# A change to a kernel

A Trainium2 kernel in raw Bass. Each change is traced through the code before it is run; then its result is given, and at the end why.

## The inputs

From the reference program:

~~~python
kernel_name = 'mk_xattn_ffn_d1_seqx_r4_dd53a2'
~~~

The reference program's inputs, by name, type and shape:

~~~text
x: float32 [16, 100, 256]
ctx_1024: float32 [16, 361, 256]
L0_xattn_q_w: float32 [256, 256]
L0_xattn_q_b: float32 [256]
L0_xattn_k_w: float32 [256, 256]
L0_xattn_k_b: float32 [256]
L0_xattn_v_w: float32 [256, 256]
L0_xattn_v_b: float32 [256]
L0_xattn_o_w: float32 [256, 256]
L0_xattn_o_b: float32 [256]
L0_ffn_router_w: float32 [8, 256]
L0_ffn_gate_w: float32 [8, 1024, 256]
L0_ffn_up_w: float32 [8, 1024, 256]
L0_ffn_down_w: float32 [8, 256, 1024]
~~~

## The kernel

This version passes the check below. Parts that the changes do not touch are left out, as marked.

~~~python
from contextlib import ExitStack
import numpy as np
import concourse.bass as bass
from concourse import mybir
F32 = mybir.dt.float32
BF16 = mybir.dt.bfloat16
I32 = mybir.dt.int32
U32 = mybir.dt.uint32
ALU = mybir.AluOpType
ACT = mybir.ActivationFunctionType
AX = mybir.AxisListType
B, S, D = 16, 100, 256
H, DH, WINDOW = 16, 16, 64
E, FF, TOPK = 8, 1024, 2
EPS = 1e-5
TOK = B * S
P = 128
DC = D // P
HC = H // DC
FC = FF // P
NPAIR = B // 2
PT = 2 * S
QH = 4
NQ = 2 * H // QH
TILE = 128
MAXT = -(-TOK // TILE)
REGION = MAXT * TILE + TILE
RW = D + 1
MAXTILES = TOPK * TOK // TILE + E
NEG = -1e30
HF = FC // 2
C_ID, C_TRI, C_ONE, C_MASK = 0, 128, 256, 384
# ... lines 33 to 39 left out
C_ALL = C_LT + (E + 1) * E
def shape_constants():
# ... lines 42 to 45 left out
    c[:, C_ONE:C_ONE + P] = 1
# ... lines 47 to 54 left out
    for n, (t, scale) in enumerate(((cos, DH ** -0.5), (sin, DH ** -0.5), (cos, 1), (sin, 1))):
# ... lines 56 to 63 left out
    rows = np.zeros((P, B + 1), np.int32)
    rows[:, :B] = np.arange(B)[None, :] * S + p[:, None]
    rows[:, B] = TOK + p
    return c, rows
def build(nc, x, ctxT, wT, bT, brow, rwT, ffw, consts, rownum, out):
    ctx = ExitStack()
    with ctx:
        def sb(name, shape, dt=F32):
            return ctx.enter_context(nc.sbuf_tensor(name, shape, dt))
        def bank(name):
            return ctx.enter_context(nc.psum_tensor(name, [P, 512], F32))
        def sem(name):
            return ctx.enter_context(nc.semaphore(name))
        slots = nc.dram_tensor("slots", (E * REGION, RW), F32, kind="Internal").ap()
        cst = sb("cst", [P, C_ALL])
        rows_sb = sb("rows_sb", [P, B + 1], I32)
        ident = cst[:, C_ID:C_ID + P]
        ident_bf = sb("ident_bf", [P, P], BF16)
        tri_bf = sb("tri_bf", [P, P], BF16)
        ones_bf = sb("ones_bf", [P, P], BF16)
        mask_bf = sb("mask_bf", [P, QH, S], BF16)
        attw = sb("attw", [P, 4, DC, D])
        attb = sb("attb", [P, 2, DC])
        biasrow = sb("biasrow", [S, 2, D])
        rw_sb = sb("rw_sb", [P, DC, E])
        eps_exp = sb("eps_exp", [P, 2])
        x_all = sb("x_all", [S, B, D])
        ctx_all = sb("ctx_all", [P, DC, TOK])
        stats = sb("stats", [S, 2, 6])
        mv = sb("mv", [S, 2, 2])
        ve = sb("ve", [S, 2])
        rstd = sb("rstd", [S, 2])
        xn = sb("xn", [S, 2, D])
        xnT = sb("xnT", [P, DC, PT])
        proj = sb("proj", [P, 2, DC * 2, S])
        swap = sb("swap", [P, 2, DC * 2, S])
        krot = sb("krot", [P, DC * 2, S])
        qrot = sb("qrot", [P, 2, DC * 2, S])
# ... lines 102 to 108 stand in the diff
        probsT = sb("probsT", [S, 2, QH, S])
        rdenT = sb("rdenT", [P, DC, S])
        ev0 = sb("ev0", [P, DC, S])
        ev1 = sb("ev1", [P, DC, S])
        att = sb("att", [P, 2, DC, S])
        stats2 = sb("stats2", [S, 2, 6])
        mv2 = sb("mv2", [S, 2, 2])
        ve2 = sb("ve2", [S, 2])
        rstd2 = sb("rstd2", [S, 2])
# ... lines 118 to 132 stand in the diff
        place = sb("place", [S, 2, E])
        placed = sb("placed", [S, TOPK * 2, E])
        dest = sb("dest", [S, TOPK * 2])
        desti = sb("desti", [S, 2, TOPK * 2], U32)
        wacc = sb("wacc", [S, E])
        credit = sb("credit", [1, 8])
        cnt = sb("cnt", [P, E])
        cnt1 = sb("cnt1", [P, E])
        crec = sb("crec", [P, E])
        meanw = sb("meanw", [P, E])
        taili = sb("taili", [P, E], U32)
        tailrow = sb("tailrow", [P, RW])
# ... lines 145 to 149 left out
        first = sb("first", [1, E + 1], I32)
        wbuf = sb("wbuf", [P, 2, 3 * DC * FF])
        xin = sb("xin", [TILE, RW])
        idnext = sb("idnext", [TILE, 1], I32)
        idnow = sb("idnow", [TILE, 1], I32)
# ... lines 155 to 157 left out
        y_sb = sb("y_sb", [TILE, D])
        b_small = bank("b_small")
        b_proj = bank("b_proj")
        b_o = bank("b_o")
        b_s = [bank(f"b_s{n}") for n in range(3)]
        b_pt = bank("b_pt")
        b_pv = bank("b_pv")
        b_gate = [b_s[0], b_s[1]]
        b_up = [b_s[2], b_pt]
# ... lines 167 to 169 left out
        def wpart(par):
            w = wbuf[:, par]
            n = DC * FF
            return (w[:, 0:n].rearrange("p (c f) -> p c f", c=DC),
                    w[:, n:2 * n].rearrange("p (c f) -> p c f", c=DC),
                    w[:, 2 * n:3 * n].rearrange("p (f d) -> p f d", d=D))
# ... lines 176 to 184 left out
        s_var = sem("s_var")
        s_rstd = sem("s_rstd")
        s_xn = sem("s_xn")
# ... lines 188 to 199 left out
        s_max = sem("s_max")
        s_p = sem("s_p")
        s_pT = sem("s_pT")
        s_pTc = sem("s_pTc")
        s_pv = sem("s_pv")
        s_rx = sem("s_rx")
        s_rT = sem("s_rT")
# ... lines 207 to 212 stand in the diff
        s_rstd2 = sem("s_rstd2")
        s_xr = sem("s_xr")
        s_x2T = sem("s_x2T")
        s_x2Tc = sem("s_x2Tc")
        s_lg = sem("s_lg")
        s_lgc = sem("s_lgc")
        s_dl = sem("s_dl")
        s_et = sem("s_et")
        s_ch = sem("s_ch")
        s_rk = sem("s_rk")
        s_rkc = sem("s_rkc")
        s_dest = sem("s_dest")
# ... lines 225 to 230 stand in the diff
        s_ew = [sem(f"s_ew{i}") for i in range(2)]
        s_in = sem("s_in")
        s_xt = sem("s_xt")
        s_xtc = sem("s_xtc")
        s_id = sem("s_id")
        s_gate = sem("s_gate")
        s_up = sem("s_up")
        s_act = sem("s_act")
        s_h = sem("s_h")
        s_down = sem("s_down")
        s_y = sem("s_y")
        s_add = sem("s_add")
        s_idnow = sem("s_idnow")
        block = ctx.enter_context(nc.Block())
        pairs = range(NPAIR)
# ... lines 246 to 248 left out
        def _(sp):
            sp.dma_start(cst[:, :], consts).then_inc(s_cst, 16)
            sp.dma_start(x_all[:, 0:2, :], x[0:2].rearrange("b s d -> s b d")).then_inc(s_x[0], 16)
            sp.dma_start(ctx_all[:, :, tokens(0)], ctxT[:, :, tokens(0)]).then_inc(s_ctx[0], 16)
            sp.dma_start(x_all[:, 2:B, :], x[2:B].rearrange("b s d -> s b d")).then_inc(s_x[1], 16)
            sp.dma_start(ctx_all[:, :, PT:TOK], ctxT[:, :, PT:TOK]).then_inc(s_ctx[1], 16)
            sp.wait_ge(s_zero, 2)
            sp.dma_start(out[TOK:TOK + P, :], tailrow[:, 0:D]).then_inc(s_out, 16)
            def key_blocks(i):
                sp.wait_ge(s_krot, i + 1)
                if i >= 2:
                    sp.wait_ge(s_s, NQ * (i - 1))
# ... lines 261 to 266 left out
            def store_x2(i):
                sp.wait_ge(s_x2, i + 1)
                sp.dma_start(out[tokens(i), :].rearrange("(b s) d -> s b d", b=2),
                             x_all[:, 2 * i:2 * i + 2, :]).then_inc(s_out, 16)
            sp.wait_ge(s_zero, 3)
            key_blocks(0)
            for i in pairs:
                if i + 1 < NPAIR:
# ... lines 275 to 277 left out
            store_x2(NPAIR - 1)
            sp.wait_ge(s_first, 1)
            for q in s_scat:
                sp.wait_ge(q, 16 * TOPK * 2 * (NPAIR // 2))
            for e in range(E):
# ... lines 283 to 285 left out
                with sp.Fori(lo, hi) as t:
                    sp.wait_ge(s_xt, t + 1)
                    sp.wait_ge(s_id, t + 1)
                    row = nc.s_assert_within(e * REGION + (t - lo) * TILE, 0, E * REGION - TILE)
                    sp.dma_start(xin[:, :], slots[bass.ds(row, TILE), :]).then_inc(s_in, 16)
            total = sp.value_load(first[0:1, E:E + 1], min_val=1, max_val=MAXTILES)
            sp.wait_ge(s_xt, total + 1)
            sp.wait_ge(s_id, total + 1)
            sp.dma_start(xin[:, :], slots[0:TILE, :]).then_inc(s_in, 16)
            added = sp.to_reg(16 * total)
            sp.wait_ge(s_out, 16 * (NPAIR + 1))
            sp.wait_ge(s_add, added)
        @block.tensor
        def _(pe):
            def quad(n):
                return n // (H // QH), n % (H // QH)
            def scores(i, n):
                N = NQ * i + n
                b, s = quad(n)
                c = s * QH // HC
                h = s * QH % HC
# ... lines 307 to 309 left out
                if N >= 3:
                    pe.wait_ge(s_p, N - 2)
                o = b_s[N % 3][0:S, 0:QH * S]
                pe.matmul(o, ident_bf[0:S, 0:S], mask_bf[0:S].rearrange("p h s -> p (h s)"),
                          start=True, stop=False)
                pe.matmul(o, qrot[:, i % 2, 2 * c + b, :],
                          kblk[:, i % 2, c, h:h + QH, b * S:(b + 1) * S],
                          start=False, stop=True).then_inc(s_s, 1)
            def probs_transpose(N):
# ... lines 319 to 325 stand in the diff
                b, s = quad(n)
                c = s * QH // HC
                pe.wait_ge(s_pTc, N + 1)
                if n == 0:
                    pe.wait_ge(s_vc, i + 1)
                if s == 0 and 2 * i + b:
                    pe.wait_ge(s_att, 2 * i + b)
                for g in range(QH // 2):
                    j = (s * QH % HC) // 2 + g
                    m = pe.matmul(b_pv[32 * j:32 * j + 32, c * PT:(c + 1) * PT],
                                  v_sb[:, i % 2, b, c * P + 32 * j:c * P + 32 * j + 32],
                                  probsT[:, N % 2, 2 * g:2 * g + 2, :],
                                  start=True, stop=True)
                m.then_inc(s_pv, 1)
            def xn_transpose(i):
                pe.wait_ge(s_xn, i + 1)
                small_free()
                for b in range(2):
                    for c in range(DC):
                        m = pe.transpose(b_small[:, (2 * c + b) * S:(2 * c + b + 1) * S],
                                         xn[:, b, c * P:(c + 1) * P], ident[0:S, 0:S])
                m.then_inc(s_xnT, 1)
                small_use(s_xnTc, i + 1)
            last_small = []
            def small_free():
                if last_small:
                    pe.wait_ge(*last_small[0])
# ... lines 353 to 373 left out
            def v_project(i):
                pe.wait_ge(s_qc, i + 1)
                for b in range(2):
                    for k in range(DC):
                        t = i * PT + b * S
                        m = pe.matmul(b_proj[0:S, b * D:(b + 1) * D], ctx_all[:, k, t:t + S], wv[:, k, :],
                                      start=(k == 0), stop=(k == DC - 1))
                m.then_inc(s_v, 1)
            def den_transpose(r):
                pe.wait_ge(s_rx, r + 1)
                small_free()
                for c in range(DC):
                    m = pe.transpose(b_small[:, c * S:(c + 1) * S],
                                     rdenx[:, c * HC:(c + 1) * HC, :].rearrange("p h d -> p (h d)"),
                                     ident[0:S, 0:S])
                m.then_inc(s_rT, 1)
                small_use(s_rTc, r + 1)
            def o_project(r):
                i, b = divmod(r, 2)
                pe.wait_ge(s_att, r + 1)
                if b == 0 and i:
                    pe.wait_ge(s_x2, i)
                for k in range(DC):
                    m = pe.matmul(b_o[0:S, b * D:(b + 1) * D], att[:, b, k, :], wo[:, k, :],
                                  start=(k == 0), stop=(k == DC - 1))
                m.then_inc(s_o, 1)
            def x2_transpose(i):
                pe.wait_ge(s_xr, i + 1)
                small_free()
                for b in range(2):
                    for c in range(DC):
                        m = pe.transpose(b_small[:, (2 * b + c) * S:(2 * b + c + 1) * S],
                                         xrow[:, i % 2, b, c * P:(c + 1) * P], ident[0:S, 0:S])
                m.then_inc(s_x2T, 1)
                small_use(s_x2Tc, i + 1)
            def route_logits(i):
                pe.wait_ge(s_x2Tc, i + 1)
                for b in range(2):
                    for c in range(DC):
                        m = pe.matmul(b_small[0:S, b * E:(b + 1) * E], xn2T[:, b, c, :], rw_sb[:, c, :],
                                      start=(c == 0), stop=(c == DC - 1))
                m.then_inc(s_lg, 1)
                small_use(s_lgc, i + 1)
            def ranks(i):
                pe.wait_ge(s_ch, i + 1)
                small_free()
                o = b_small[0:S, 0:2 * E]
                pe.matmul(o, tri_bf[0:S, 0:S], chosen[:, :, :].rearrange("p b e -> p (b e)"),
                          start=True, stop=False)
                pe.matmul(o, ones_bf[0:S, 0:S], before[:, 0:2, :].rearrange("p b e -> p (b e)"),
                          start=False, stop=True).then_inc(s_rk, 1)
# ... lines 425 to 467 stand in the diff
                    m = pe.transpose(b_xt[:, c * TILE:(c + 1) * TILE], xin[:, c * P:(c + 1) * P], ident)
                m.then_inc(s_xt, 1)
            pe.wait_ge(s_first, 1)
            tile_transpose(0)
            with pe.Fori(0, E // 2) as ep:
                for par in range(2):
                    gate, up, down = wpart(par)
# ... lines 475 to 477 left out
                    loaded = pe.to_reg(16 * (ep + 1))
                    pe.wait_ge(s_first, 1)
                    pe.wait_ge(s_ew[par], loaded)
                    with pe.Fori(lo, hi) as t:
# ... lines 482 to 491 left out
                        for half in range(2):
                            pe.wait_ge(s_h, 2 * t + half + 2)
                            if half == 0:
                                pe.wait_ge(s_y, t + 1)
                            for f in range(half * HF, (half + 1) * HF):
                                m = pe.matmul(b_y[:, 0:D], hT[:, f, :], down[:, f, :],
                                              start=(f == 0), stop=(f == FC - 1))
                            if half == 0:
                                m.then_inc(s_down, 1)
                                tile_transpose(t + 1)
                            else:
                                m.then_inc(s_down, 1)
        @block.scalar
        def _(act_e):
# ... lines 506 to 510 left out
            a.dma_start(biasrow[:, :, :], brow).then_inc(s_x[0], 16)
# ... lines 512 to 515 left out
            def evac_proj(i, which, ready, done):
                a.wait_ge(ready, i + 1)
                if i >= 1:
                    a.wait_ge(s_krot if which else s_qrot, i)
                for c in range(DC):
                    m = nc.scalar.activation(proj[:, which, 2 * c:2 * c + 2, :],
                                             b_proj[:, c * PT:(c + 1) * PT].rearrange("p (b s) -> p b s", b=2),
# ... lines 523 to 547 stand in the diff
                        nc.scalar.copy(probsT[:, M % 2].rearrange("p h s -> p (h s)"),
# ... lines 549 to 555 stand in the diff
                        nc.scalar.copy(xnT[:, :, :].rearrange("p c t -> p (c t)"),
# ... lines 557 to 588 stand in the diff
                    hi = expert_silu(e)
                    a.wait_ge(s_down, 2 * hi + 1)
                    a.dma_start(wbuf[:, par], ffw[bass.ds(e + 2, 1)].rearrange("e p n -> (e p) n")
                                ).then_inc(s_ew[par], 16)
            for e in range(E - 2, E):
                expert_silu(e)
        @block.vector
        def _(v):
            V = nc.vector
            links = [0]
            def link(ins):
                links[0] += 1
                ins.then_inc(dve, 1)
                v.wait_ge(dve, links[0])
            def bc(ap, shape):
                return ap.to_broadcast(shape)
            v.wait_ge(s_cst, 16)
            V.tensor_copy(ident_bf[:, :], cst[:, C_ID:C_ID + P]).then_inc(s_setup, 1)
            V.tensor_copy(tri_bf[:, :], cst[:, C_TRI:C_TRI + P]).then_inc(s_setup, 1)
            V.tensor_copy(ones_bf[:, :], cst[:, C_ONE:C_ONE + P]).then_inc(s_setup, 1)
# ... lines 609 to 616 stand in the diff
                    links[0] += 1
                v.wait_ge(dve, links[0])
                for b in range(2):
                    ins = V.bn_aggr(m[:, b, :], st[:, b, :])
                ins.then_inc(done, 1)
            def xn_stats(i):
                v.wait_ge(s_x[min(i, 1)], 16 if i else 64)
                norm_stats(x_all[:, 2 * i:2 * i + 2, :], stats, mv, s_var)
            def xn_write(i):
                v.wait_ge(s_rstd, i + 1)
                if i:
                    v.wait_ge(s_xnT, i)
                for b in range(2):
                    ins = V.tensor_scalar(xn[:, b, :], x_all[:, 2 * i + b, :], mv[:, b, 0:1], rstd[:, b:b + 1],
                                          ALU.subtract, ALU.mult)
                ins.then_inc(s_xn, 1)
            rope = cst[:, C_ROPE:C_ROPE + 4 * S].rearrange("p (t s) -> p t s", t=4)
            def rotate(i, which, ready, o, done):
                v.wait_ge(ready, i + 1)
                src, sw = proj[:, which], swap[:, which]
                link(V.stream_shuffle(sw, src, [p ^ (DH // 2) for p in range(32)]))
                V.tensor_tensor(src, src, bc(rope[:, 2 * which:2 * which + 1, :], [P, 2 * DC, S]), ALU.mult)
                link(V.tensor_tensor(sw, sw, bc(rope[:, 2 * which + 1:2 * which + 2, :], [P, 2 * DC, S]), ALU.mult))
                V.tensor_tensor(o, src, sw, ALU.add).then_inc(done, 1)
# ... lines 641 to 644 left out
            def q_rotate(i):
                if i >= 2:
                    v.wait_ge(s_s, NQ * (i - 1))
                rotate(i, 0, s_qc, qrot[:, i % 2], s_qrot)
            def v_write(i):
                v.wait_ge(s_v, i + 1)
                if i >= 2:
                    v.wait_ge(s_pv, NQ * (i - 1))
                V.tensor_tensor(v_sb[:, i % 2], b_proj[0:S, 0:2 * D].rearrange("p (b d) -> p b d", b=2),
                                bc(biasrow[:, 0:1, :], [S, 2, D]), ALU.add).then_inc(s_vc, 1)
            def den(r):
                v.wait_ge(s_p, 4 * r + 4)
                link(V.reciprocal(rden[:, r % 2, :], psums[:, r % 2, :]))
                if r:
                    v.wait_ge(s_rT, r)
                V.tensor_copy(rdenx[:, :, :], bc(rden[:, r % 2, :].unsqueeze(2), [S, H, DH])).then_inc(s_rx, 1)
            def attend(r):
                b = r % 2
                v.wait_ge(s_pv, 4 * r + 4)
                v.wait_ge(s_rTc, r + 1)
                pv = b_pv[:, 0:DC * PT].rearrange("p (c h s) -> p c h s", c=DC, h=2)
                V.scalar_tensor_tensor(out=ev0[:, :, :], in0=pv[:, :, 0, :], scalar=cst[:, C_PAR:C_PAR + 1],
                                       in1=rdenT[:, :, :], op0=ALU.mult, op1=ALU.mult)
                link(V.scalar_tensor_tensor(out=ev1[:, :, :], in0=pv[:, :, 1, :],
                                            scalar=cst[:, C_PAR + 1:C_PAR + 2],
                                            in1=rdenT[:, :, :], op0=ALU.mult, op1=ALU.mult))
                if r >= 2:
                    v.wait_ge(s_o, r - 1)
                V.tensor_tensor(att[:, b], ev0[:, :, :], ev1[:, :, :], ALU.add).then_inc(s_att, 1)
# ... lines 674 to 680 stand in the diff
                norm_stats(xs, stats2, mv2, s_var2)
            def rows_write(i):
                v.wait_ge(s_rstd2, i + 1)
                if i >= 2:
                    v.wait_ge(s_scat[i % 2], 16 * TOPK * 2 * (i // 2))
                for b in range(2):
                    V.tensor_copy(xrow[:, i % 2, b, D:RW].bitcast(I32), rows_sb[0:S, 2 * i + b:2 * i + b + 1])
                    ins = V.tensor_scalar(xrow[:, i % 2, b, 0:D], x_all[:, 2 * i + b, :], mv2[:, b, 0:1],
                                          rstd2[:, b:b + 1], ALU.subtract, ALU.mult)
                ins.then_inc(s_xr, 1)
            def choose(i):
                v.wait_ge(s_lg, i + 1)
# ... lines 693 to 732 stand in the diff
                link(V.tensor_reduce(dest[:, :], placed[:, :, :], AX.X, ALU.add))
# ... lines 734 to 741 stand in the diff
                        v.wait_ge(s_s, N + 1)
                        if N >= 4:
                            v.wait_ge(s_p, N - 3)
                        V.tensor_reduce(negmax[:, N % 4, :],
# ... lines 746 to 778 stand in the diff
            link(V.tensor_tensor(over[:, :, :], bc(cnt[0:1, :].unsqueeze(2), [1, E, MAXT - 1]),
                                 cst[0:1, C_THR:C_LT].rearrange("p (e j) -> p e j", e=E), ALU.is_gt))
            link(V.tensor_reduce(ntile[:, :], over[:, :, :], AX.X, ALU.add))
            link(V.tensor_scalar(ntile1[:, :], ntile[:, :], 1.0, None, ALU.add))
            link(V.tensor_tensor(upto[:, :, :], bc(ntile1[:, :].unsqueeze(1), [1, E + 1, E]),
                                 cst[0:1, C_LT:C_ALL].rearrange("p (j e) -> p j e", e=E), ALU.mult))
            link(V.tensor_reduce(first_f[:, :], upto[:, :, :], AX.X, ALU.add))
# ... lines 786 to 792 stand in the diff
                V.tensor_copy(xT[:, :, :].rearrange("p c t -> p (c t)"), b_xt[:, 0:DC * TILE]).then_inc(s_xtc, 1)
            copy_xt(0)
            with v.Fori(0, E) as e:
                lo = v.value_load(first[0:1, bass.ds(e, 1)], min_val=0, max_val=MAXTILES)
                hi = v.value_load(first[0:1, bass.ds(e + 1, 1)], min_val=0, max_val=MAXTILES)
                with v.Fori(lo, hi) as t:
                    for half in range(2):
                        v.wait_ge(s_up, 2 * t + half + 1)
                        v.wait_ge(s_act, 2 * t + half + 1)
                        v.wait_ge(s_down, 2 * t + 1)
                        V.tensor_tensor(hT[:, half * HF:(half + 1) * HF, :].rearrange("p f t -> p (f t)"),
                                        b_up[half][:, :], act[:, half].rearrange("p f t -> p (f t)"),
# ... lines 805 to 811 stand in the diff
        def _(g):
            G = nc.gpsimd
            G.memset(tailrow[:, :], 0.0).then_inc(s_zero, 1)
            G.memset(eps_exp[:, :], -0.5).then_inc(s_zero, 1)
            G.memset(kblk[:, :, :, :, :].rearrange("p a c h t -> p (a c h t)"), 0.0).then_inc(s_zero, 1)
            ps = [0]
            def inverse_deviation(i, var, m, v_e, o, done, used):
                g.wait_ge(var, i + 1)
                if i:
                    g.wait_ge(used, i)
                G.tensor_scalar(v_e[:, :], m[:, :, 1], EPS, None, ALU.add).then_inc(pool_self, 1)
                ps[0] += 1
                g.wait_ge(pool_self, ps[0])
                G.tensor_tensor(o[:, :], v_e[:, :], eps_exp[0:S, :], ALU.pow).then_inc(done, 1)
            def scatter(i):
                g.wait_ge(s_dest, i + 1)
                for k in range(TOPK):
                    for b in range(2):
                        c = 2 * k + b
                        G.indirect_dma_start(slots, bass.IndirectOffsetOnAxis(desti[:, i % 2, c:c + 1], 0),
                                             xrow[:, i % 2, b, :], None).then_inc(s_scat[i % 2], 16)
# ... lines 833 to 843 stand in the diff
            g.wait_ge(pool_self, ps[0])
            g.wait_ge(s_tail, 1)
# ... lines 846 to 870 stand in the diff
                g.wait_ge(s_first, 1)
                g.wait_ge(s_add, added)
def kernel(**inputs):
    import concourse.bacc as _bacc
    from concourse.bass_utils import run_bass_kernel_spmd as _run
    def arr(n):
# ... lines 877 to 885 left out
    brow = np.ascontiguousarray(np.broadcast_to(np.stack([arr(f"L0_xattn_{n}_b") for n in "vo"]), (S, 2, D)))
# ... lines 887 to 894 left out
    out = nc.dram_tensor("out_0", (TOK + P, D), F32, kind="ExternalOutput").ap()
    build(nc, *args, out)
    r = _run(nc, [{f"in_{k}": a for k, a in host.items()}], core_ids=[0])
    return r.results[0]["out_0"][:TOK].reshape(B, S, D)
~~~

## The check

Each version is built for the chip and then run in the instruction-level simulator with its race detector on. The run must end, and the outputs must be finite and agree with the reference within bounds. A version can fail by a data race, a semaphore race, a deadlock, NaN or inf, wrong values, a read of memory that it has not written, or a refusal by the build. The simulator fills memory that was never written with NaN and refuses most reads of bytes that still belong to an earlier tile.

## Change 1, to the kernel above

~~~diff
--- before.py
+++ after.py
@@ -102,7 +102,7 @@
         kblk = sb("kblk", [P, 2, DC, HC, PT])
         v_sb = sb("v_sb", [S, 2, 2, D])
         negmax = sb("negmax", [S, 4, QH])
-        probs = sb("probs", [S, 2, QH, S])
+        probs = sb("probs", [S, 3, QH, S])
         psums = sb("psums", [S, 2, H])
         rden = sb("rden", [S, 2, H])
         rdenx = sb("rdenx", [S, H, DH])
@@ -118,15 +118,15 @@
         xrow = sb("xrow", [S, 2, 2, RW])
         xn2T = sb("xn2T", [P, 2, DC, S])
         logits = sb("logits", [S, 2, E])
-        top = sb("top", [S, 2, E])
+        top = sb("top", [S, NPAIR, 2, E])
         topi = sb("topi", [S, 2, E], U32)
         choice = sb("choice", [S, TOPK, 2])
-        sel = sb("sel", [S, 2, TOPK * 2, E])
-        delta = sb("delta", [S, TOPK, 2])
-        etop = sb("etop", [S, TOPK, 2])
-        esum = sb("esum", [S, 2])
-        erec = sb("erec", [S, 2])
-        wtop = sb("wtop", [S, TOPK, 2])
+        sel = sb("sel", [S, NPAIR, TOPK * 2, E])
+        delta = sb("delta", [S, TOPK, B])
+        etop = sb("etop", [S, TOPK, B])
+        esum = sb("esum", [S, B])
+        erec = sb("erec", [S, B])
+        wtop = sb("wtop", [S, TOPK, B])
         wsel = sb("wsel", [S, NPAIR, TOPK * 2, E])
         chosen = sb("chosen", [S, 2, E], BF16)
         before = sb("before", [S, 3, E], BF16)
@@ -207,6 +207,7 @@
         s_rTc = sem("s_rTc")
         s_att = sem("s_att")
         s_o = sem("s_o")
+        s_xob = sem("s_xob")
         s_x2 = sem("s_x2")
         s_out = sem("s_out")
         s_var2 = sem("s_var2")
@@ -225,6 +226,7 @@
         s_scat = [sem(f"s_scat{i}") for i in range(2)]
         s_wacc = sem("s_wacc")
         s_cnt = sem("s_cnt")
+        s_wsum = sem("s_wsum")
         s_tail = sem("s_tail")
         s_tails = [sem(f"s_tails{e}") for e in range(E)]
         s_first = sem("s_first")
@@ -319,7 +321,7 @@
                 pe.wait_ge(s_p, N + 1)
                 pe.wait_ge(s_pTc, N)if N else None
                 for h in range(QH):
-                    m = pe.transpose(b_pt[0:S, h * S:(h + 1) * S], probs[:, N % 2, h, :], ident[0:S, 0:S])
+                    m = pe.transpose(b_pt[0:S, h * S:(h + 1) * S], probs[:, N % 3, h, :], ident[0:S, 0:S])
                 m.then_inc(s_pT, 1)
             def values(N):
                 i, n = divmod(N, NQ)
@@ -425,43 +427,45 @@
                 small_use(s_rkc, i + 1)
             pe.wait_ge(s_cst, 16)
             pe.wait_ge(s_setup, 4)
-            for i in range(-1, NPAIR + 1):
-                cur, nxt, prv = 0 <= i < NPAIR, i + 1 < NPAIR, 0 <= i - 1
+            for i in range(-1, NPAIR + 2):
+                cur, nxt, prv, old = 0 <= i < NPAIR, i + 1 < NPAIR, 0 <= i - 1 < NPAIR, 0 <= i - 2
                 for n in range(NQ):
                     N = NQ * i + n
                     if cur:
                         scores(i, n)
-                    if 0 <= N - 1 < NQ * NPAIR:
-                        probs_transpose(N - 1)
+                    if 0 <= N - 2 < NQ * NPAIR:
+                        probs_transpose(N - 2)
+                    if n == 0 and old:
+                        route_logits(i - 2)
+                    if n == 0 and prv:
+                        o_project(2 * i - 2)
                     if n == 1 and nxt:
                         k_project(i + 1)
-                    if n == 1 and prv:
-                        den_transpose(2 * i - 1)
-                    if 0 <= N - 2 < NQ * NPAIR:
-                        values(N - 2)
-                    if n == 2 and nxt:
-                        xn_transpose(i + 1)
                     if n == 3 and nxt:
                         q_project(i + 1)
-                    if n == 3 and prv:
-                        o_project(2 * i - 1)
                     if n == 5 and nxt:
                         v_project(i + 1)
-                    if n == 5 and cur:
+                    if n == 4 and prv:
+                        o_project(2 * i - 1)
+                    if 0 <= N - 3 < NQ * NPAIR:
+                        values(N - 3)
+                    if n == 1 and nxt:
+                        xn_transpose(i + 1)
+                    if n == 2 and prv:
+                        den_transpose(2 * i - 1)
+                    if n == 3 and old:
+                        ranks(i - 2)
+                    if n == 6 and cur:
                         den_transpose(2 * i)
-                    if n == 5 and prv:
+                    if n == 7 and prv:
                         x2_transpose(i - 1)
-                    if n == 6 and prv:
-                        route_logits(i - 1)
-                    if n == 7 and cur:
-                        o_project(2 * i)
-                    if n == 7 and prv:
-                        ranks(i - 1)
+            pe.wait_ge(s_ch, NPAIR)
+            small_free()
+            pe.matmul(b_small[:, 0:E], ones_bf[0:S, :], before[:, 2, :],
+                      start=True, stop=True).then_inc(s_cnt, 1)
             pe.wait_ge(s_wacc, 1)
-            small_free()
-            pe.matmul(b_small[:, 0:E], ones_bf[0:S, :], before[:, 2, :], start=True, stop=True)
-            pe.matmul(b_small[:, E:2 * E], cst[0:S, C_ONE:C_ONE + P], wacc[:, :],
-                      start=True, stop=True).then_inc(s_cnt, 1)
+            pe.matmul(b_o[:, 0:E], cst[0:S, C_ONE:C_ONE + P], wacc[:, :],
+                      start=True, stop=True).then_inc(s_wsum, 1)
             def tile_transpose(t):
                 pe.wait_ge(s_in, 16 * (t + 1))
                 for c in range(DC):
@@ -523,25 +527,25 @@
                                              ACT.Identity, bias=attb[:, which, c:c + 1])
                 m.then_inc(done, 1)
             a.wait_ge(s_w, 16 * 3)
-            for i in range(-1, NPAIR + 1):
-                cur, nxt, prv = 0 <= i < NPAIR, i + 1 < NPAIR, 0 <= i - 1
+            for i in range(-1, NPAIR + 2):
+                cur, nxt, prv = 0 <= i < NPAIR, i + 1 < NPAIR, 0 <= i - 1 < NPAIR
                 for n in range(NQ):
                     N = NQ * i + n
                     if cur:
                         a.wait_ge(s_max, N + 1)
-                        if N >= 2:
-                            a.wait_ge(s_pT, N - 1)
+                        if N >= 3:
+                            a.wait_ge(s_pT, N - 2)
                         r = 2 * i + n // 4
                         if n % 4 == 0 and r >= 2:
                             a.wait_ge(s_rx, r - 1)
                         for h in range(QH):
                             k = n % 4 * QH + h
-                            m = nc.scalar.activation(probs[:, N % 2, h, :], b_s[N % 3][0:S, h * S:(h + 1) * S],
+                            m = nc.scalar.activation(probs[:, N % 3, h, :], b_s[N % 3][0:S, h * S:(h + 1) * S],
                                                      ACT.Exp, bias=negmax[:, N % 4, h:h + 1],
                                                      accum_out=psums[:, r % 2, k:k + 1])
                         m.then_inc(s_p, 1)
-                    if 0 <= N - 1 < NQ * NPAIR:
-                        M = N - 1
+                    if 0 <= N - 2 < NQ * NPAIR:
+                        M = N - 2
                         a.wait_ge(s_pT, M + 1)
                         if M >= 2:
                             a.wait_ge(s_pv, M - 1)
@@ -549,7 +553,6 @@
                                        b_pt[0:S, 0:QH * S]).then_inc(s_pTc, 1)
                     if n == 1 and nxt:
                         evac_proj(i + 1, 1, s_k, s_kc)
-                    if n == 2 and nxt:
                         a.wait_ge(s_xnT, i + 2)
                         if i >= 0:
                             a.wait_ge(s_q, i + 1)
@@ -557,32 +560,37 @@
                                        b_small[:, 0:DC * PT]).then_inc(s_xnTc, 1)
                     if n == 3 and nxt:
                         evac_proj(i + 1, 0, s_q, s_qc)
-                    for r in ([2 * i - 1] if n == 1 and prv else []) + ([2 * i] if n == 5 and cur else []):
+                    for r in ([2 * i - 1] if n == 2 and prv else []) + ([2 * i] if n == 6 and cur else []):
                         a.wait_ge(s_rT, r + 1)
                         if r >= 1:
                             a.wait_ge(s_att, r)
                         nc.scalar.copy(rdenT[:, :, :].rearrange("p c s -> p (c s)"),
                                        b_small[:, 0:DC * S]).then_inc(s_rTc, 1)
-                    if n == 5 and prv:
+                    if n == 7 and prv:
                         a.wait_ge(s_x2T, i)
                         if i >= 2:
                             a.wait_ge(s_lg, i - 1)
                         nc.scalar.copy(xn2T[:, :, :, :].rearrange("p b c s -> p (b c s)"),
                                        b_small[:, 0:DC * PT]).then_inc(s_x2Tc, 1)
-                    if n == 7 and prv:
-                        a.wait_ge(s_dl, i)
-                        nc.scalar.activation(etop[:, :, :], delta[:, :, :], ACT.Exp).then_inc(s_et, 1)
+            a.wait_ge(s_dl, 1)
+            nc.scalar.activation(etop[:, :, :], delta[:, :, :], ACT.Exp).then_inc(s_et, 1)
             a.wait_ge(s_first, 1)
+            def take_ids(t):
+                a.wait_ge(s_in, 16 * (t + 1))
+                a.wait_ge(s_idnow, t + 1)
+                nc.scalar.copy(idnext[:, :], xin[:, D:RW].bitcast(I32)).then_inc(s_id, 1)
             def expert_silu(e):
                 lo = a.value_load(first[0:1, bass.ds(e, 1)], min_val=0, max_val=MAXTILES)
                 hi = a.value_load(first[0:1, bass.ds(e + 1, 1)], min_val=0, max_val=MAXTILES)
                 with a.Fori(lo, hi) as t:
+                    take_ids(t + 1)
                     for half in range(2):
                         a.wait_ge(s_gate, 2 * t + half + 1)
                         a.wait_ge(s_h, 2 * t + half + 1)
                         nc.scalar.activation(act[:, half].rearrange("p f t -> p (f t)"),
                                              b_gate[half][:, :], ACT.Silu).then_inc(s_act, 1)
                 return hi
+            take_ids(0)
             with a.Fori(0, E // 2 - 1) as ep:
                 for par in range(2):
                     e = 2 * ep + par
@@ -609,8 +617,6 @@
             V.tensor_copy(mask_bf[:, :, :],
                           bc(cst[:, C_MASK:C_MASK + S].unsqueeze(1), [P, QH, S])).then_inc(s_setup, 1)
             link(V.memset(before[:, :, :], 0.0))
-            for n, free in enumerate((s_xt, s_id, s_y, s_h, s_down)):
-                V.memset(credit[:, n:n + 1], 0.0).then_inc(free, 1)
             def norm_stats(src, st, m, done):
                 for b in range(2):
                     V.bn_stats(st[:, b, :], src[:, b, :]).then_inc(dve, 1)
@@ -674,7 +680,7 @@
             def residual(i):
                 v.wait_ge(s_o, 2 * i + 2)
                 xs = x_all[:, 2 * i:2 * i + 2, :]
-                link(V.tensor_tensor(xs, xs, bc(biasrow[:, 1:2, :], [S, 2, D]), ALU.add))
+                v.wait_ge(s_xob, i + 1)
                 ins = V.tensor_tensor(xs, b_o[0:S, 0:2 * D].rearrange("p (b d) -> p b d", b=2), xs, ALU.add)
                 ins.then_inc(s_x2, 1)
                 v.wait_ge(s_x2, i + 1)
@@ -693,40 +699,32 @@
                 V.tensor_copy(logits[:, :, :].rearrange("p b e -> p (b e)"), b_small[0:S, 0:2 * E]).then_inc(s_lgc, 1)
                 v.wait_ge(s_lgc, i + 1)
                 for b in range(2):
-                    V.max(top[:, b, :], logits[:, b, :]).then_inc(dve, 1)
+                    V.max(top[:, i, b, :], logits[:, b, :]).then_inc(dve, 1)
                     links[0] += 1
                 v.wait_ge(dve, links[0])
-                V.tensor_tensor(delta[:, :, :].rearrange("p k b -> p b k"), top[:, :, 0:TOPK],
-                                bc(top[:, :, 0:1], [S, 2, TOPK]), ALU.subtract).then_inc(s_dl, 1)
                 for b in range(2):
-                    V.max_index(topi[:, b, :], top[:, b, :], logits[:, b, :]).then_inc(dve, 1)
+                    V.max_index(topi[:, b, :], top[:, i, b, :], logits[:, b, :]).then_inc(dve, 1)
                     links[0] += 1
+            def choose_masks(i):
                 v.wait_ge(dve, links[0])
                 link(V.tensor_copy(choice[:, :, :].rearrange("p k b -> p b k"), topi[:, :, 0:TOPK]))
-                if i:
-                    v.wait_ge(s_rk, i)
-                m = sel[:, i % 2]
+                m = sel[:, i]
+                V.tensor_copy(before[:, 0, :], before[:, 2, :])
                 link(V.tensor_tensor(m, bc(cst[0:S, C_EXP:C_EXP + E].unsqueeze(1), [S, 4, E]),
                                      bc(choice[:, :, :].rearrange("p k b -> p (k b)").unsqueeze(2), [S, 4, E]),
                                      ALU.is_equal))
-                V.tensor_copy(before[:, 0, :], before[:, 2, :])
+            def choose_counts(i):
+                m = sel[:, i]
                 link(V.tensor_tensor(chosen[:, :, :], m[:, 0:2, :], m[:, 2:4, :], ALU.add))
                 link(V.tensor_tensor(before[:, 1, :], before[:, 0, :], chosen[:, 0, :], ALU.add))
                 V.tensor_tensor(before[:, 2, :], before[:, 1, :], chosen[:, 1, :], ALU.add).then_inc(s_ch, 1)
-                v.wait_ge(s_et, i + 1)
-                link(V.tensor_tensor(esum[:, :], etop[:, 0, :], etop[:, 1, :], ALU.add))
-                link(V.reciprocal(erec[:, :], esum[:, :]))
-                link(V.tensor_tensor(wtop[:, :, :], etop[:, :, :], bc(erec[:, :].unsqueeze(1), [S, TOPK, 2]), ALU.mult))
-                link(V.tensor_tensor(wsel[:, i], m,
-                                     bc(wtop[:, :, :].rearrange("p k b -> p (k b)").unsqueeze(2), [S, 4, E]),
-                                     ALU.mult))
             def places(i):
                 v.wait_ge(s_rk, i + 1)
                 V.tensor_tensor(place[:, :, :], b_small[0:S, 0:2 * E].rearrange("p (b e) -> p b e", b=2),
                                 bc(cst[0:S, C_BASE:C_BASE + E].unsqueeze(1), [S, 2, E]), ALU.add
                                 ).then_inc(s_rkc, 1)
                 v.wait_ge(s_rkc, i + 1)
-                m = sel[:, i % 2]
+                m = sel[:, i]
                 for k in range(TOPK):
                     ins = V.tensor_tensor(placed[:, 2 * k:2 * k + 2, :], m[:, 2 * k:2 * k + 2, :], place[:, :, :], ALU.mult)
                 link(ins)
@@ -734,8 +732,11 @@
                 if i >= 2:
                     v.wait_ge(s_scat[i % 2], 16 * TOPK * 2 * (i // 2))
                 V.tensor_copy(desti[:, i % 2, :], dest[:, :]).then_inc(s_dest, 1)
+            for n, free in enumerate((s_xt, s_id, s_y, s_h, s_down, s_idnow)):
+                V.memset(credit[:, n:n + 1], 0.0).then_inc(free, 1)
+            xn_stats(0)
             for i in range(-1, NPAIR + 2):
-                cur, nxt, prv = 0 <= i < NPAIR, i + 1 < NPAIR, 0 <= i - 1 < NPAIR
+                cur, nxt, prv, old = 0 <= i < NPAIR, i + 1 < NPAIR, 0 <= i - 1 < NPAIR, 0 <= i - 2
                 for n in range(NQ):
                     N = NQ * i + n
                     if cur:
@@ -746,33 +747,39 @@
                                         b_s[N % 3][0:S, 0:QH * S].rearrange("p (h s) -> p h s", h=QH),
                                         AX.X, ALU.max, negate=True).then_inc(s_max, 1)
                     if n == 0 and nxt:
-                        xn_stats(i + 1)
-                    if n == 0 and prv:
+                        xn_write(i + 1)
+                    if n == 1 and prv:
                         den(2 * i - 1)
-                    if n == 0 and 0 <= i - 2 < NPAIR:
-                        places(i - 2)
-                    if n == 1 and nxt:
-                        xn_write(i + 1)
-                    if n == 2 and prv:
-                        attend(2 * i - 1)
+                    if n == 1 and old:
+                        choose(i - 2)
+                    if n == 2 and old:
+                        choose_masks(i - 2)
                     if n == 2 and nxt:
                         k_rotate(i + 1)
-                    if n == 4 and prv:
-                        residual(i - 1)
-                    if n == 4 and cur:
-                        den(2 * i)
+                    if n == 3 and old:
+                        choose_counts(i - 2)
+                    if n == 3 and prv:
+                        attend(2 * i - 1)
+                    if n == 4 and old:
+                        places(i - 2)
                     if n == 4 and nxt:
                         q_rotate(i + 1)
+                    if n == 5 and cur:
+                        den(2 * i)
                     if n == 5 and prv:
-                        rows_write(i - 1)
+                        residual(i - 1)
                     if n == 6 and nxt:
                         v_write(i + 1)
                     if n == 6 and cur:
                         attend(2 * i)
                     if n == 7 and prv:
-                        choose(i - 1)
-            V.tensor_reduce(wacc[:, :], wsel[:, :, :, :].rearrange("p i k e -> p e (i k)"), AX.X,
-                            ALU.add).then_inc(s_wacc, 1)
+                        rows_write(i - 1)
+                    if n == 7 and i + 2 < NPAIR:
+                        xn_stats(i + 2)
+            V.tensor_tensor(delta[:, :, :].rearrange("p k t -> p t k"),
+                            top[:, :, :, 0:TOPK].rearrange("p i b k -> p (i b) k"),
+                            bc(top[:, :, :, 0:1].rearrange("p i b k -> p (i b) k"), [S, B, TOPK]),
+                            ALU.subtract).then_inc(s_dl, 1)
             v.wait_ge(s_cnt, 1)
             link(V.tensor_copy(cnt[:, :], b_small[:, 0:E]))
             V.tensor_tensor(taili[:, :], cnt[:, :], cst[:, C_TAIL:C_TAIL + E], ALU.add).then_inc(s_tail, 1)
@@ -786,7 +793,19 @@
             V.tensor_copy(first[:, :], first_f[:, :]).then_inc(s_first, 1)
             link(V.tensor_scalar(cnt1[:, :], cnt[:, :], 1.0, None, ALU.max))
             link(V.reciprocal(crec[:, :], cnt1[:, :]))
-            link(V.tensor_tensor(meanw[:, :], b_small[:, E:2 * E], crec[:, :], ALU.mult))
+            v.wait_ge(s_et, 1)
+            link(V.tensor_tensor(esum[:, :], etop[:, 0, :], etop[:, 1, :], ALU.add))
+            link(V.reciprocal(erec[:, :], esum[:, :]))
+            link(V.tensor_tensor(wtop[:, :, :], etop[:, :, :], bc(erec[:, :].unsqueeze(1), [S, TOPK, B]), ALU.mult))
+            for k in range(TOPK):
+                ins = V.tensor_tensor(wsel[:, :, 2 * k:2 * k + 2, :], sel[:, :, 2 * k:2 * k + 2, :],
+                                      bc(wtop[:, k, :].rearrange("p (i b) -> p i b", b=2).unsqueeze(3),
+                                         [S, NPAIR, 2, E]), ALU.mult)
+            link(ins)
+            V.tensor_reduce(wacc[:, :], wsel[:, :, :, :].rearrange("p i k e -> p e (i k)"), AX.X,
+                            ALU.add).then_inc(s_wacc, 1)
+            v.wait_ge(s_wsum, 1)
+            link(V.tensor_tensor(meanw[:, :], b_o[:, 0:E], crec[:, :], ALU.mult))
             v.wait_ge(s_first, 1)
             def copy_xt(t):
                 v.wait_ge(s_xt, t + 2)
@@ -805,7 +824,7 @@
                                         ALU.mult).then_inc(s_h, 1)
                     copy_xt(t + 1)
                     v.wait_ge(s_down, 2 * t + 3)
-                    v.wait_ge(s_idnow, t + 1)
+                    v.wait_ge(s_idnow, t + 2)
                     V.tensor_scalar(y_sb[:, :], b_y[:, 0:D], meanw[:, bass.ds(e, 1)], None,
                                     ALU.mult).then_inc(s_y, 1)
         @block.gpsimd
@@ -833,11 +852,17 @@
             g.wait_ge(s_zero, 3)
             for i in range(-1, NPAIR + 2):
                 if i + 1 < NPAIR:
-                    inverse_deviation(i + 1, s_var, mv, ve, rstd, s_rstd, s_xn)
+                    if i == -1:
+                        inverse_deviation(0, s_var, mv, ve, rstd, s_rstd, s_xn)
+                    g.wait_ge(s_xn, i + 2)
+                    xs = x_all[:, 2 * i + 2:2 * i + 4, :]
+                    G.tensor_tensor(xs, xs, biasrow[:, 1:2, :].to_broadcast([S, 2, D]), ALU.add).then_inc(s_xob, 1)
                 if 0 <= i - 2 < NPAIR:
                     scatter(i - 2)
                 if 0 <= i - 1 < NPAIR:
                     inverse_deviation(i - 1, s_var2, mv2, ve2, rstd2, s_rstd2, s_xr)
+                if i + 2 < NPAIR:
+                    inverse_deviation(i + 2, s_var, mv, ve, rstd, s_rstd, s_xn)
             g.wait_ge(s_out, 16)
             G.tensor_copy(tailrow[:, D:RW].bitcast(I32), rows_sb[:, B:B + 1]).then_inc(pool_self, 1)
             ps[0] += 1
@@ -846,25 +871,17 @@
             for e in range(E):
                 G.indirect_dma_start(slots, bass.IndirectOffsetOnAxis(taili[:, e:e + 1], 0),
                                      tailrow[:, :], None).then_inc(s_tails[e], 16)
-            def take_ids(arrived):
-                g.wait_ge(s_first, 1)
-                g.wait_ge(s_in, arrived)
-                G.tensor_copy(idnext[:, :], xin[:, D:RW].bitcast(I32)).then_inc(s_id, 1)
             g.wait_ge(s_first, 1)
             total = g.value_load(first[0:1, E:E + 1], min_val=1, max_val=MAXTILES)
             g.wait_ge(s_out, 16 * (NPAIR + 1))
-            take_ids(16)
             with g.Fori(0, total) as t:
-                taken, copied = g.to_reg(t + 2), g.to_reg(t + 1)
-                arrived, added = g.to_reg(16 * (t + 2)), g.to_reg(16 * (t + 1))
+                taken, added = g.to_reg(t + 2), g.to_reg(16 * (t + 1))
                 g.wait_ge(s_first, 1)
                 g.wait_ge(s_id, taken)
                 G.tensor_copy(idnow[:, :], idnext[:, :]).then_inc(s_idnow, 1)
                 g.wait_ge(s_first, 1)
-                g.wait_ge(s_idnow, copied)
-                take_ids(arrived)
-                g.wait_ge(s_first, 1)
                 g.wait_ge(s_y, taken)
+                g.wait_ge(s_idnow, taken)
                 G.indirect_dma_start(out, bass.IndirectOffsetOnAxis(idnow[:, 0:1], 0), y_sb[:, :], None,
                                      bounds_check=TOK + P - 1, oob_is_err=True,
                                      compute_op=ALU.add).then_inc(s_add, 16)
~~~

### Trace

1. Hunks in order.
 - Buffers: `probs` goes from 2 to 3 slots. `top` and `sel` become per pair, and `delta/etop/esum/erec/wtop` span all 16 batches.
 - New semaphores: `s_xob` and `s_wsum`.
 - PE: transposes lag scores by 2 and values lag by 3. `o_project`, `den_transpose`, `x2_transpose`, `route_logits` and `ranks` move. The count matmul comes earlier, and the weight sum goes to `b_o`.
 - ScalarE: `s_pT` wait `N-2`, copy `M=N-2`, one final Exp, and `take_ids`.
 - VectorE: credits gain `s_idnow`, `residual` waits on `s_xob`, `choose` is split in three, the weight arithmetic goes to the tail, and the `s_idnow` wait becomes `t+2`.
 - Pool: adds the o-bias into `x_all`, and loses `take_ids`.

2. Space. `probs` adds 1600 bytes, `top` 448, `sel` 896, and the small ones a few hundred. The big tensors are `wbuf` 49152, `kblk` 25600, `x_all` 16384 and `ctx_all` 12800 bytes per partition, far below about 208 KiB.

3. Probs ring. Is slot N%3 free? Exp N waits `s_pT >= N-2`, so transpose N-3 is done. At N=3 that is count 1, transpose 0. `probsT[M%2]` waits `s_pv >= M-1`, so values M-2 is done; values N-4 ran one PE step earlier. PE transpose N-2 waits `s_pTc >= N-2`, given by copy N-3 in the previous scalar step. Last trips: transpose 63 at N=65 and values 63 at N=66, both in iteration 8, and ScalarE's bound matches.

4. `b_pv`. Can values(8i) overwrite before attend(2i-1)? It waits `s_att >= 2i`. Attend(2i-1), at vector n=3, needs `s_pv >= 8i` (values 8i-1, PE n=2) and `s_rTc >= 2i` (n=2). It runs ahead of PE's values at n=3, so there is no cycle. Values(8i+4), at n=7, waits for attend(2i) at n=6, which needs values(8i+3) at n=6 and the den transpose at n=6. Ordered.

5. `b_small` in iteration i. `route_logits(i-2)` has no `small_free`, which raises a question. The preceding user is `x2_transpose(i-2)` at n=7 of i-1, and `pe.wait_ge(s_x2Tc, i + 1)` covers its reader. Then `xn_transpose` waits `s_lgc`, `den_transpose(2i-1)` waits `s_xnTc`, `ranks(i-2)` waits `s_rTc`, `den_transpose(2i)` waits `s_rkc` from places at n=4, and x2 waits `s_rTc`. Every reader sits at or before the step that needs it. Iteration 9 runs logits(7) and ranks(7); the count matmul then waits `s_ch` 8 and `s_rkc` 8.

6. Removed `v.wait_ge(s_rk, i)`. It protected `chosen` and `before` from PE's reads. `places(i-1)` runs at n=4 of iteration i+1 and waits `s_rk >= i`; `choose_masks(i)` runs in iteration i+2 on the same queue. That wait also orders the unlinked write of `before[:, 2]` (`s_ch`) ahead of the copy that reads it, since ranks waited on `s_ch`. The copy into `before[:, 0]` is followed by a linked mask op and then another link before `before[:, 0]` is used. Closed.

7. `choose` to `choose_masks`: the latter starts with `v.wait_ge(dve, links[0])`, covering both `max_index` ops. `sel[:, i]` is kept for each pair, so the late weights see all of them.

8. o_project and residual. `o_project(2i-2)` at n=0 waits `s_att >= 2i-1` (n=6 of i-1) and `s_x2 >= i-1` (n=5 of i-1). `o_project(2i-1)` at n=4 follows attend at n=3. `residual(i-1)` at n=5 has both. Attend's `s_o >= r-1` holds in each case.

9. Pool bias add. Is `x_all` still being read? `g.wait_ge(s_xn, i + 2)` covers stats and normalisation of pair i+1, and through the `s_x` waits also the x and `biasrow` DMAs. `residual(i)` waits `s_xob >= i+1`. The operands are SBUF fp32, legal on Pool.

10. Norm prefetch. `xn_stats(i+2)` overwrites `mv` at n=7. Pool's read of the old value ended before `s_rstd`, awaited in `xn_write(i+1)`. `rstd` is rewritten after `s_xn >= i+2`. Pool order in iteration i is xn (n=0), scatter from places (n=4), var2 (n=5), var (n=7), matching the vector order. At i=-1, `xn_stats(0)` precedes the loop. `rows_write(i-1)` at n=7 needs `s_rstd2 >= i`, which Pool gives before waiting on var. No cycle. Its `s_scat` wait concerns pair i-3, scattered in Pool iteration i-1.

11. Tail. `top` as `(i b)` merges, since i stride 16 = 2·8; `delta` is [S,16,2] and all written. Exp waits `s_dl` 1 and the vector waits `s_et` 1. `wsel` takes [S,8,2,E] operands, `wtop[:, k, :]` giving i, b and a zero-stride e: three free dims, which fit. Both `k` writes precede the link and the reduce. PE waits `s_wacc`, writes `b_o`, and the vector waits `s_wsum`.

12. `b_o` is read for `meanw` after `s_first` was raised. Could `tile_transpose(0)` write that bank? It does if `b_xt` aliases `b_o`; the alias lines (167 to 169) are left out. If `b_y` is the alias, its first write waits on `s_h`, raised by a vector op after `meanw`. The old code read `b_small` in the same window, so the exposure exists only if `b_xt` is `b_o`. Not decidable from the printed lines.

13. Ids. The credit makes `s_idnow` 1. `take_ids(0)` needs `s_in` 16 and `s_idnow` 1, and gives `s_id` 2. Pool t=0 waits `s_id` 2 and raises `s_idnow` to 2. `take_ids(1)` needs `s_idnow` 2 and `s_in` 32; load 1 needs `s_xt` 2 and `s_id` 2, both present. At general t, `take_ids(t+1)` needs Pool's copy t, after `s_add` 16t, after y(t-1), whose Silu is already issued. The last, `take_ids(total)`, needs `s_idnow` total+1 and the extra SP load; both exist. `y_sb` at t waits `s_idnow >= t+2`, hence the add of t-1. `idnow` is rewritten after the same add.

14. Does ScalarE keep the ids intact? Even in fp32, ids up to 1727 are exact. The bitcast read is a 4-byte SBUF operand.

15. Weighing. No certain fault appears. The riskiest new access is the `b_o` read for `meanw`, closed on the data side by `v.wait_ge(s_wsum, 1)` with only the hidden alias open. The id handover is closed by `a.wait_ge(s_idnow, t + 1)`. The forecast is a pass; if not, a race on that bank would be first.

Verdict before the run: it passes the check (chance of passing: 82 in 100).

### Result

The version passed the check.

## Why change 1 passed

A near version failed with a data race:

~~~text
RaceCondition: Single-core race (core 0)
WRITE(probs) without proper synchronization with prior op READ(probs) which is PE instruction #69, but this WRITE is only synchronized with PE instructions through #68.
Prior Instruction I-685 :  PE Matmult wait:S[s_pTc]>=4 out=[dt.float32@b_pt_set:[[512, 100], [1, 100]]] in=[dt.float32@cst_set:[[1078, 100], [1, 100]], dt.float32@probs_set:[[1200, 100], [1, 100]]] start_tensor_calc=True stop_tensor_calc=True is_transpose=True tile_size=(128, 128) tile_position=(0, 0) 
[cut]
~~~

From that version to this one:

~~~diff
--- before.py
+++ after.py
@@ -322,5 +322,5 @@
                 pe.wait_ge(s_pTc, N)if N else None
                 for h in range(QH):
-                    m = pe.transpose(b_pt[0:S, h * S:(h + 1) * S], probs[:, N % 2, h, :], ident[0:S, 0:S])
+                    m = pe.transpose(b_pt[0:S, h * S:(h + 1) * S], probs[:, N % 3, h, :], ident[0:S, 0:S])
                 m.then_inc(s_pT, 1)
             def values(N):
~~~

The easiest place to break is the three-slot `probs` ring, where writer and reader must use one modulus and the free-wait's count must include the last read of the slot. ScalarE writes `probs[:, N % 3, h, :]` after `a.wait_ge(s_pT, N - 2)`, which covers transposes 0 to N-3. The previous user of slot N%3 is transpose N-3, provided PE also reads `probs[:, N % 3, h, :]`. That line keeps the count sufficient.

The near version left PE at `probs[:, N % 2, h, :]`. The named read waits `s_pTc`>=4, so it belongs to transpose 4, which then reads slot 0. Exp 6 also writes slot 0 but waits only for `s_pT` 4, meaning transposes 0 to 3.

The message does not name the write's index. Exp 6 is likely: through `s_max` 7 it is also ordered after scores(6), issued immediately before transpose 4. That fits "only synchronized with PE instructions through #68", with the read at #69.

With `N % 3`, transpose 4 reads slot 1, whose next writer, Exp 7, waits `s_pT` 5. The deciding rule comes from the code: a free-wait covers a reuse only when its count includes the last read of that slot, and a count at the ring's distance does so when reader and writer index the same ring. The message confirms the missing order.

On a chip. No chip run of this version is shown, and a pass in the simulator leaves that open.

The trace in hindsight. The forecast was right. Step 3 decided it: the `s_pT` count frees slot N%3. It did not quote PE's own index, the line on which the near version fails.

One number is false. Step 2 says `sel` adds "896"; `[S, 2, 4, 8]` to `[S, 8, 4, 8]` in fp32 is 256 to 1024 bytes, so 768. Space is unaffected.

Step 12 rested on the left-out lines for `b_xt` and `b_y`. The pass shows no race in the simulator on the `b_o` read for `meanw`, but does not reveal the aliases. Step 5 leaned on `small_use`, whose body is also left out. The trace named no second fault.

To carry over. When a ring between two engines gains a slot, check that the declaration, the writer's index, the reader's index and the free-wait's distance all use the new depth, by naming which read the wait covers for one reused slot.
